# A change to a kernel

A Trainium2 kernel in raw Bass. Each change is traced through the code before it is run; then its result is given, and at the end why.

## The inputs

From the reference program:

~~~python
kernel_name = 'mk_xattn_ffn_d2_seqx_r4_e6f02d'
~~~

The reference program's inputs, by name, type and shape:

~~~text
x: float32 [64, 128, 512]
ctx_2048: float32 [64, 128, 512]
L0_ffn_w_up: float32 [1024, 512]
L0_ffn_w_down: float32 [512, 1024]
L1_ffn_workspace: float32 [16, 512]
L1_ffn_compete_w: float32 [16, 512]
L1_ffn_compete_b: float32 [16]
L1_ffn_write_w: float32 [512, 512]
L1_ffn_write_b: float32 [512]
L1_ffn_in_proj_w: float32 [1536, 512]
L1_ffn_in_proj_b: float32 [1536]
L1_ffn_out_proj_w: float32 [512, 512]
L1_ffn_out_proj_b: float32 [512]
L1_ffn_ig_w: float32 [1, 512]
L1_ffn_ig_b: float32 [1]
L1_ffn_norm_pre_w: float32 [512]
L1_ffn_norm_post_w: float32 [512]
~~~

## The kernel

This version passes the check below. Parts that the changes do not touch are left out, as marked.

~~~python
from contextlib import ExitStack
import concourse.bass as bass
from concourse import mybir
F32 = mybir.dt.float32
BF16 = mybir.dt.bfloat16
ALU = mybir.AluOpType
ACT = mybir.ActivationFunctionType
AX = mybir.AxisListType
def at_least(eng, sem, count):
    if isinstance(count, int) and count <= 0:
        return
    assert isinstance(count, int) or count.min_val >= 1
    eng.wait_ge(sem, count)
class Held:
    def __init__(self, eng, passed):
        self.eng, self.passed = eng, passed
    def wait_ge(self, sem, count):
        self.eng.wait_ge(sem, count)
        if not isinstance(count, int):
            self.eng.sem_inc(self.passed, 1)
class Semaphores:
    def __init__(self, nc, prefix, stack):
        self.nc, self.prefix, self.handles = nc, prefix, []
        stack.callback(self.clear)
    def __call__(self, name):
        self.handles.append(self.nc.alloc_semaphore(self.prefix + name))
        return self.handles[-1]
    def clear(self):
        self.nc.clear_and_free_semaphores(self.handles)
        self.nc.all_engine_barrier()
class Step:
    GROUPS, SLOTS = 128, 3
    def __init__(self, turn, k):
        self.turn, self.k = turn, k
    def exists(self, ahead):
        return not isinstance(self.turn, int) or 0 <= self.k + ahead < self.GROUPS
    def group(self, ahead):
        return self.turn * 6 + (self.k + ahead)
    def batch(self, ahead):
        return self.turn * 3 + (self.k + ahead) // 2
    def half(self, ahead):
        return (self.k + ahead) % 2
    def slot(self, ahead):
        return (self.k + ahead) // 2 % self.SLOTS
    def lap(self, ahead):
# ... lines 46 to 59 stand in the diff
    def __init__(self, nc, st, w_upT, w_downT, heads_out, recips, hadamard):
        def sb(name, shape, dt):
            return st.enter_context(nc.sbuf_tensor("w_" + name, shape, dt))
        sem = Semaphores(nc, "w_", st)
        KU, KD = w_upT.shape[0] // 128, w_downT.shape[0] // 128
        NU, ND = w_upT.shape[1], w_downT.shape[1]
        assert KU * NU == KD * ND
        self.N = KU * NU
        self.up_rows = w_upT.rearrange("(k p) n -> p k n", p=128)
        self.down_rows = w_downT.rearrange("(k p) n -> p k n", p=128)
        self.C1, self.RI = float(KU * 128) ** -0.5, float(KD * 128) ** -0.5
        self.rows = heads_out.rearrange("(b g) (j r) m -> b (g j) r m", g=2, r=32)
        self.recips, self.hadamard = recips, hadamard
        self.up, self.down = sb("up_ternary", [128, KU, NU], BF16), sb("down_ternary", [128, KD, ND], BF16)
        self.coef = sb("coef", [128, 2], F32)
        self.identf, self.identb = sb("identf", [128, 128], F32), sb("identb", [128, 128], BF16)
        self.had = sb("had", [128, 384], F32)
        self.sums, self.recip = sb("sums", [128, 4, 32], F32), sb("recip", [128, 4, 32], F32)
        self.rows_in = [[sb(f"{n}{i}", [128, 512], F32) for i in range(3)] for n in ("first_in", "second_in", "third_in")]
        self.sums_loaded, self.recips_stored = ([sem(f"{n}{i}") for i in range(4)] for n in ("sums_loaded", "recips_stored"))
        self.x_loaded, self.o_loaded, self.r_loaded = ([sem(f"{n}{i}") for i in range(4)] for n in ("x_loaded", "o_loaded", "r_loaded"))
        self.recip_done = sem("recip_done")
    def recip_rows(self, b):
        return self.recips[b].rearrange("(h o p) m -> h o (p m)", h=8, o=1).to_broadcast([8, 16, 512])
def attention0(nc, x, ctx, ctxT, ident, heads_out, ffn):
    B, C, M = x.shape
    D = 16
    H = C // D
    G = 4
    GROUPS = B * H // G
    NT = M // 128
    KROW = 6 * D
    KALL = KROW + 2
    EPS = 1e-5
    NB = Step.SLOTS
    SCALE = float(D) ** -0.5
    assert GROUPS == Step.GROUPS
    with ExitStack() as st:
        def sb(name, shape, dt):
# ... lines 99 to 165 left out
            elif s.exists(-back):
                pe.wait_ge(exp_done, s.group(-back) * SCORES + (before if before < TURN else before - 1) + 1)
        @block.sync
        def _(sp):
            held = Held(sp, sp_passed)
            def load_weights(j):
                c = j % 4
                src = ffn.up_rows[:, c:c + 1, :] if j % 8 < 4 else ffn.down_rows[:, 2 * c:2 * c + 2, :]
                sp.dma_start(w_in[:, c, :].rearrange("p (k n) -> p k n", k=src.shape[1]), src).then_inc(w_loaded[c], 16)
            def step(s):
                if 119 <= s.k:
                    sp.wait_ge(w_sums_done, s.k - 118)
                    load_weights(s.k - 115)
                if s.k == 117:
                    for j in range(4):
                        load_weights(j)
                    for p in range(2):
                        sp.wait_ge(out_stored[p], 16 * 4)
                    for b in range(4):
                        sp.dma_start(ffn.sums[:, b, :], ffn.rows[b, :, 16, :].rearrange("h (p m) -> h p m", m=32)).then_inc(ffn.sums_loaded[b], 16)
                if s.half(8) == 0 and s.exists(8):
                    b, i = s.batch(8), s.slot(8)
                    at_least(held, q_split_done, b - (NB - 1))
                    at_least(held, k_split_done, b - (NB - 1))
                    at_least(held, v_done, b - (NB - 1))
                    sp.dma_start(x_in[i][:, :], by_channel(x[b])).then_inc(x_loaded[i], 16)
                    sp.dma_start(c_in[i][:, :], by_channel(ctx[b])).then_inc(c_loaded[i], 16)
                    sp.dma_start(cT_in[i][:, :].rearrange("p (t c) -> p t c", t=NT), ctxT[b].rearrange("(t p) c -> p t c", p=128)).then_inc(cT_loaded[i], 16)
                if s.k == -7:
                    sp.dma_start(identf[:, :], ident).then_inc(ident_loaded, 16)
                    sp.dma_start(had[:, 0:128], ffn.hadamard).then_inc(ident_loaded, 16)
                if s.half(4) == 0 and s.exists(4):
                    b, i = s.batch(4), s.slot(4)
                    if s.k != -4:
                        held.wait_ge(q_split_done, b + 1)
                    held.wait_ge(k_split_done, b + 1)
                    at_least(held, scores_filled, (b - (NB - 1)) * (2 * SCORES))
                    if s.k != -4:
                        for n, part in enumerate((0, 0, 1, 1, 0, 2)):
# ... lines 205 to 211 stand in the diff
            sp.wait_ge(q_split_done, B)
            sp.wait_ge(k_split_done, B)
            sp.wait_ge(v_done, B)
            for b in range(FIRST):
                sp.dma_start(ffn.rows_in[0][b][:, :], x[b]).then_inc(ffn.x_loaded[b], 16)
                sp.dma_start(ffn.rows_in[1][b][:, :], ffn.rows[b, :, 0:16, :]).then_inc(ffn.o_loaded[b], 16)
                sp.wait_ge(ffn.recips_stored[b], 16)
                sp.dma_start(ffn.rows_in[2][b][:, :], ffn.recip_rows(b)).then_inc(ffn.r_loaded[b], 16)
            for j in range(12, 16):
                sp.wait_ge(w_ternary_done, j - 11)
                load_weights(j)
            for i in range(2):
                sp.wait_ge(out_stored[i], 16 * GROUPS // 2)
        @block.gpsimd
        def _(pool):
            pool.memset(neg_half[:, :], -0.5).then_inc(preset, 1)
            pool.wait_ge(preset, 1)
            pool.memset(V[0][:, :, :, D:2 * D], 1.0).then_inc(preset, 1)
            pool.wait_ge(preset, 2)
            held = Held(pool, pool_passed)
            LINKS = 9
            def step(s):
                if s.half(6) == 0 and s.exists(6):
                    b, i = s.batch(6), s.slot(6)
                    def link(n, ins):
                        ins.then_inc(pool_chain, 1)
                        held.wait_ge(pool_chain, b * LINKS + n)
                    held.wait_ge(moments_done, b + 1)
                    link(1, pool.tensor_scalar(var_eps[:, :], mean_var[:, i, 1:2], 1.0, EPS, ALU.mult, ALU.add))
                    if s.k == -4:
                        pool.wait_ge(q_split_done, 1)
                    link(2, pool.tensor_tensor(rstd[:, :], var_eps[:, :], neg_half[:, :], ALU.pow))
                    if s.k == -6:
                        pool.sem_inc(pool_chain, 4)
                if s.half(6) == 0 and s.exists(6) and s.k != -6:
                    b, i = s.batch(6), s.slot(6)
                    link(3, pool.tensor_scalar(z[:, :], x_in[i][:, :], mean_var[:, i, 0:1], rstd[:, :], ALU.subtract, ALU.mult))
                    at_least(held, Q_loaded[i], s.lap(6) * 96)
                    q = q_split[:, i]
                    link(4, pool.tensor_scalar(q[:, 0, :], z[:, :], 1.0, 0.0, ALU.mult, ALU.add))
                    link(5, pool.tensor_tensor(rest[:, 0, :], z[:, :], q[:, 0, :], ALU.subtract))
                    link(6, pool.tensor_scalar(q[:, 1, :], rest[:, 0, :], 1.0, 0.0, ALU.mult, ALU.add))
                    pool.tensor_tensor(q[:, 2, :], rest[:, 0, :], q[:, 1, :], ALU.subtract).then_inc(q_split_done, 1)
                    held.wait_ge(q_split_done, b + 1)
                if s.half(5) == 0 and s.exists(5):
                    b, i = s.batch(5), s.slot(5)
                    def link(n, ins):
                        ins.then_inc(pool_chain, 1)
                        held.wait_ge(pool_chain, b * LINKS + n)
                    held.wait_ge(c_loaded[i], s.lap(5) * 16 + 16)
                    at_least(held, K_loaded[i], s.lap(5) * 96)
                    k = k_split[:, i]
                    link(7, pool.tensor_scalar(k[:, 0, :], c_in[i][:, :], 1.0, 0.0, ALU.mult, ALU.add))
                    link(8, pool.tensor_tensor(rest[:, 1, :], c_in[i][:, :], k[:, 0, :], ALU.subtract))
                    link(9, pool.tensor_scalar(k[:, 1, :], rest[:, 1, :], 1.0, 0.0, ALU.mult, ALU.add))
                    pool.tensor_tensor(k[:, 2, :], rest[:, 1, :], k[:, 1, :], ALU.subtract).then_inc(k_split_done, 1)
                    held.wait_ge(k_split_done, b + 1)
                if s.k == -3:
                    for i in range(1, NB):
                        pool.memset(K[i][KROW:KALL, :, :], 1.0).then_inc(preset, 1)
                        pool.wait_ge(preset, 1 + 2 * i)
                        pool.memset(V[i][:, :, :, D:2 * D], 1.0).then_inc(preset, 1)
                        pool.wait_ge(preset, 2 + 2 * i)
                if s.half(3) == 0 and s.exists(3):
                    b, i = s.batch(3), s.slot(3)
                    held.wait_ge(cT_loaded[i], s.lap(3) * 16 + 16)
# ... lines 278 to 284 stand in the diff
            pool.tensor_tensor(w_root[:, :], w_scale[:, 1:2], w_half[:, :], ALU.pow).then_inc(w_root_done, 1)
        @block.vector
        def _(dve):
            held = Held(dve, dve_passed)
            def step(s):
                if s.exists(2):
                    g, p = s.group(2), s.half(2)
                    for u in range(2 * G):
                        dve.wait_ge(max_filled, g * (2 * G) + (u + 1))
                        dve.tensor_reduce(neg_max[:, p, 2 * u:2 * u + 2], max_ps[u % 2][:, :, :], AX.X, ALU.max,
                                          negate=True).then_inc(max_taken, 1)
                    dve.wait_ge(max_taken, g * (2 * G) + 2 * G)
                    at_least(dve, max_turned, g - 1)
                    dve.tensor_copy(max_parts[:, p, 0:G * NT], neg_max[:, p, :]).then_inc(max_hi_done, 1)
                    dve.wait_ge(max_hi_done, g + 1)
                    dve.tensor_tensor(max_parts[:, p, G * NT:2 * G * NT], neg_max[:, p, :], max_parts[:, p, 0:G * NT],
                                      ALU.subtract).then_inc(max_parts_done, 1)
                    dve.wait_ge(max_parts_done, g + 1)
                if s.half(7) == 0 and s.exists(7):
                    b, i = s.batch(7), s.slot(7)
                    dve.wait_ge(x_loaded[i], s.lap(7) * 16 + 16)
                    dve.bn_stats(stats[:, :], x_in[i][:, :]).then_inc(stats_done, 1)
                    at_least(dve, q_split_done, b - (NB - 1))
                    held.wait_ge(stats_done, b + 1)
                    dve.bn_aggr(mean_var[:, i, :], stats[:, :]).then_inc(moments_done, 1)
                    dve.wait_ge(moments_done, b + 1)
                if s.k == -7:
                    q = q_split[:, 0]
                    dve.wait_ge(pool_chain, 2)
                    dve.tensor_scalar(z[:, :], x_in[0][:, :], mean_var[:, 0, 0:1], rstd[:, :], ALU.subtract, ALU.mult).then_inc(first_chain, 1)
                    dve.wait_ge(first_chain, 1)
                    dve.tensor_copy(q[:, 0, :], z[:, :]).then_inc(first_chain, 1)
                    dve.wait_ge(first_chain, 2)
                    dve.tensor_tensor(rest[:, 0, :], z[:, :], q[:, 0, :], ALU.subtract).then_inc(first_chain, 1)
                    dve.wait_ge(first_chain, 3)
                    dve.tensor_copy(q[:, 1, :], rest[:, 0, :]).then_inc(first_chain, 1)
                    dve.wait_ge(first_chain, 4)
                    dve.tensor_tensor(q[:, 2, :], rest[:, 0, :], q[:, 1, :], ALU.subtract).then_inc(q_split_done, 1)
                if s.k == -5:
                    dve.memset(K[0][KROW:KALL, :, :], 1.0).then_inc(first_ones, 1)
                    dve.wait_ge(ident_loaded, 32)
                    dve.tensor_copy(identb[:, :], identf[:, :]).then_inc(ident_ready, 1)
                    dve.tensor_copy(had[:, 128:256], had[:, 0:128]).then_inc(ident_ready, 1)
                    dve.tensor_scalar(had[:, 256:384], had[:, 0:128], -1.0, None, ALU.mult).then_inc(ident_ready, 1)
                    dve.memset(w_ones[:, :], 1.0).then_inc(ident_ready, 1)
                if 118 <= s.k:
                    j = s.k - 118
                    dve.wait_ge(w_loaded[j % 4], j // 4 * 16 + 16)
                    dve.tensor_reduce(w_sums[:, j // 4, j % 4:j % 4 + 1], w_in[:, j % 4, :], AX.X, ALU.add,
                                      apply_absolute_value=True).then_inc(w_sums_done, 1)
                if 119 <= s.k < 119 + FIRST:
# ... lines 336 to 342 stand in the diff
            dve.tensor_scalar(w_scale[:, :], w_total[:, :], 1.0 / (128 * ffn.N), 1e-5, ALU.mult, ALU.max).then_inc(w_scale_done, 1)
            dve.wait_ge(w_scale_done, 1)
            dve.reciprocal(w_inv[:, :], w_scale[:, :]).then_inc(w_inv_done, 1)
            dve.wait_ge(w_inv_done, 1)
            for j in range(8):
                i, c = j // 4, j % 4
                dst = ffn.up[:, c, :] if i == 0 else ffn.down[:, 2 * c:2 * c + 2, :].rearrange("p k n -> p (k n)")
                dve.wait_ge(w_loaded[c], i * 16 + 48)
                dve.tensor_scalar(w_in[:, c, :], w_in[:, c, :], w_inv[:, i:i + 1], ROUND, ALU.mult, ALU.add).then_inc(w_rounded, 1)
                dve.wait_ge(w_rounded, j + 1)
                dve.tensor_scalar(w_in[:, c, :], w_in[:, c, :], ROUND - 1.0, ROUND + 1.0, ALU.max, ALU.min).then_inc(w_clipped, 1)
                dve.wait_ge(w_clipped, j + 1)
                dve.tensor_scalar(dst, w_in[:, c, :], ROUND, None, ALU.subtract).then_inc(w_ternary_done, 1)
            dve.tensor_scalar(w_step[:, :], w_scale[:, :], ffn.C1 * ffn.RI ** 0.5, None, ALU.mult).then_inc(w_step_done, 1)
            dve.wait_ge(w_step_done, 1)
            dve.tensor_scalar(w_floor[:, :], w_step[:, 0:1], 127.0e5 ** 0.5, None, ALU.mult).then_inc(w_floor_done, 1)
            dve.wait_ge(w_floor_done, 1)
            dve.reciprocal(ffn.coef[:, 0:1], w_floor[:, :]).then_inc(w_coef_done, 1)
            dve.wait_ge(w_root_done, 1)
            dve.tensor_scalar(ffn.coef[:, 1:2], w_step[:, 0:1], w_root[:, :], 1.0, ALU.mult, ALU.mult).then_inc(w_coef_done, 1)
            dve.wait_ge(w_coef_done, 2)
            dve.wait_ge(w_ternary_done, 8)
        @block.tensor
        def _(pe):
            def step(s):
                for k in range(SCORES):
                    if s.exists(0):
                        g, i = s.group(0), s.slot(0)
                        if k == 0 and s.k == 0:
                            pe.wait_ge(preset, 2 * NB)
                            pe.wait_ge(first_ones, 1)
                        if k == 0:
                            pe.wait_ge(max_rows_in_Q[s.half(0)], s.pair(0) * 32 + 32)
                        wait_ring(pe, s, use_of(k))
                        h, n = s.half(0) * G + k // NT, k % NT * 128
                        pe.matmul(ring(s, use_of(k))[:, :], K[i][:, h, n:n + 128], Q[i][:, h, :],
                                  start=True, stop=True).then_inc(scores_filled, 1)
                    if s.exists(1) and k == TURN - 1:
                        g, p = s.group(1), s.half(1)
                        pe.wait_ge(max_parts_done, g + 1)
                        if s.k == -1:
                            pe.wait_ge(ident_ready, 4)
                        wait_ring(pe, s, TURN)
                        pe.transpose(turned(s), max_parts[:, p, :], identb[:, :]).then_inc(max_turned, 1)
                    if s.exists(2) and k % 2 == 1:
                        g, i, u = s.group(2), s.slot(2), k // 2
                        if u == 0 and s.half(2) == 0:
                            pe.wait_ge(Q_loaded[i], s.lap(2) * 96 + 96)
                            pe.wait_ge(K_loaded[i], s.lap(2) * 96 + 96)
                        at_least(pe, max_taken, g * (2 * G) + (u - 1))
                        h = s.half(2) * G + u // 2
                        for j in range(2):
                            m = (u % 2 * 2 + j) * 128
                            last = pe.matmul(max_ps[u % 2][:, j, :], Q[i][0:KROW, h, m:m + 128], K[i][0:KROW, h, :],
                                             start=True, stop=True)
                        last.then_inc(max_filled, 1)
                    if s.k == 126 and k == 6:
                        pe.wait_ge(w_sums_done, 8)
                        pe.wait_ge(max_taken, GROUPS * 2 * G)
                        pe.matmul(max_ps[0][:, 0, 0:8], w_ones[:, :], w_sums[:, :, :].rearrange("p i j -> p (i j)"),
                                  start=True, stop=True).then_inc(w_total_filled, 1)
                    if s.exists(-1) and k % NT == NT - 1:
                        g, i, p, t = s.group(-1), s.slot(-1), s.half(-1), k // NT
                        if t == 0:
                            pe.wait_ge(exp_done, g * SCORES + SCORES)
                            pe.wait_ge(v_done, s.batch(-1) + 1)
                            at_least(pe, out_copied, g)
                        for j in range(G):
# ... lines 411 to 417 stand in the diff
                for k in range(SCORES):
                    if s.exists(0):
                        g, p = s.group(0), s.half(0)
                        if k < NT:
                            at_least(act, pv_done, (g - 2) * NT + (k + 1))
                        act.wait_ge(scores_filled, g * SCORES + (k + 1))
                        act.activation(P[p][k // NT][:, k % NT, :], ring(s, use_of(k))[:, :], ACT.Exp, scale=SCALE).then_inc(exp_done, 1)
                    if s.exists(-2) and k == 1:
                        g, p = s.group(-2), s.half(-2)
                        act.wait_ge(pv_done, g * NT + NT)
                        at_least(act, out_stored[p], s.pair(-2) * 16)
                        act.activation(out_sb[:, p, :], pv_ps[:, :], ACT.Copy).then_inc(out_copied, 1)
                    if s.exists(-2) and k == 3:
                        g, p = s.group(-2), s.half(-2)
                        act.wait_ge(out_copied, g + 1)
                        act.dma_start(heads_out[g], out_sb[:, p, :]).then_inc(out_stored[p], 16)
                    if s.exists(1) and k == TURN - 1:
                        g, p = s.group(1), s.half(1)
                        act.wait_ge(max_turned, g + 1)
                        at_least(act, max_rows_in_Q[p], s.pair(1) * 32)
                        act.activation(max_rows[:, p, :], turned(s), ACT.Copy).then_inc(max_rows_done, 1)
                    if s.exists(1) and k == TURN:
                        g, p, i = s.group(1), s.half(1), s.slot(1)
                        act.wait_ge(max_rows_done, g + 1)
                        for t in range(2):
                            act.dma_start(Q[i][KROW + t:KROW + t + 1, p * G:(p + 1) * G, :],
                                          max_rows[t * G * NT:(t + 1) * G * NT, p, :]).then_inc(max_rows_in_Q[p], 16)
# ... lines 445 to 451 stand in the diff
    def exists(self, back):
        return not isinstance(self.turn, int) or 0 <= self.k - back < self.n
    def batch(self, back):
        return self.turn * 8 + (self.k - back)
    def slot(self, back, slots):
        return (self.k - back) % slots
# ... lines 458 to 471 stand in the diff
    CK = C // 128
    up, down, coef = ffn.up, ffn.down, ffn.coef
    I = up.shape[2]
    IK = I // 128
    C1 = float(C) ** -0.5
    EPS = 1e-5
    rows, recips = ffn.rows, ffn.recips
    identf, identb, had = ffn.identf, ffn.identb, ffn.had
    sums, recip = ffn.sums, ffn.recip
    sums_loaded, recips_stored, recip_done = ffn.sums_loaded, ffn.recips_stored, ffn.recip_done
    with ExitStack() as st:
        def sb(name, shape, dt):
            return st.enter_context(nc.sbuf_tensor("b_" + name, shape, dt))
        sem = Semaphores(nc, "b_", st)
        x_in, o_in, r_in = (first + [sb(n, [128, C], F32)] for first, n in zip(ffn.rows_in, ("x_in3", "o_in3", "r_in3")))
        scaled = sb("scaled", [128, C], F32)
        x1 = sb("x1", [128, 8, C], F32)
        stats, mean_var = sb("stats", [128, 6], F32), sb("mean_var", [128, 8, 2], F32)
        var_eps, rstd = sb("var_eps", [128, 8], F32), sb("rstd", [128, 8], F32)
        shift = sb("shift", [128, 8], F32)
        neg_half = sb("neg_half", [128, 1], F32)
        z, za, zb = sb("z", [128, 2, C], F32), sb("za", [128, C], F32), sb("zb", [128, 2, C], F32)
        zT = [sb(f"zT{i}", [128, CK, 128], F32) for i in range(2)]
        amax1, v1, mul1 = sb("amax1", [128, 8], F32), sb("v1", [128, 8], F32), sb("mul1", [128, 8], F32)
        ek, kd = sb("ek", [128, 8], F32), sb("kd", [128, 8], F32)
        amax2, v2, mul2, out_mul = sb("amax2", [128, 8], F32), sb("v2", [128, 8], F32), sb("mul2", [128, 8], F32), sb("out_mul", [128, 8], F32)
        rnd1, q1 = sb("rnd1", [128, C], F32), sb("q1", [128, 2, C], BF16)
        q1T = [sb(f"q1T{i}", [128, CK, 128], BF16) for i in range(2)]
        relu, sq = sb("relu", [128, I], F32), sb("sq", [128, 2, I // 2], F32)
        ua = sb("ua", [128, I], F32)
        u = [sb(f"u{i}", [128, IK, 128], F32) for i in range(2)]
        rnd2, q2 = sb("rnd2", [128, 2, I], F32), sb("q2", [128, 2, I], BF16)
        q2T = [sb(f"q2T{i}", [128, IK, 128], BF16) for i in range(2)]
        x2 = sb("x2", [128, 2, C], F32)
        def ps(name, shape, dt):
            return st.enter_context(nc.psum_tensor("b_" + name, shape, dt))
        zT_ps, t1_ps = ps("zT_ps", [128, CK, 128], F32), ps("t1_ps", [128, C], F32)
        qT_ps, hT_ps = ps("qT_ps", [128, IK, 128], BF16), ps("hT_ps", [128, IK, 128], F32)
        t2_ps, out_ps = ps("t2_ps", [128, I], F32), ps("out_ps", [128, C], F32)
# ... lines 511 to 523 left out
        def _(sp):
# ... lines 525 to 540 left out
            def step(t):
# ... lines 542 to 551 left out
            pipeline(sp, B, 7, step, lead=10, ahead=4)
# ... lines 553 to 555 left out
        def _(pool):
# ... lines 557 to 559 left out
            def step(t):
# ... lines 561 to 597 left out
            pipeline(pool, B, 3, step, lead=10)
        @block.vector
        def _(dve):
# ... lines 601 to 606 left out
            def step(t):
# ... lines 608 to 687 left out
            pipeline(dve, B, 7, step, lead=10, ahead=4)
        @block.tensor
        def _(pe):
            def step(t):
# ... lines 692 to 719 left out
                if t.exists(6):
                    b, i = t.batch(6), t.slot(6, 2)
                    pe.wait_ge(q2_done, b + 1)
                    pe.wait_ge(q1T_done, min(b + 4, B) if isinstance(b, int) else b + 4)
# ... lines 724 to 742 left out
            pipeline(pe, B, 8, step, lead=10)
        @block.scalar
        def _(act):
            def step(t):
# ... lines 747 to 802 left out
            pipeline(act, B, 5, step, lead=10)
# ... lines 804 to 851 left out
def causal_attention(nc, x, ctx, ctxT, ident, after, causal_cols, x_out, w):
# ... lines 853 to 858 left out
    with ExitStack() as st:
# ... lines 860 to 902 left out
        def _(sp):
# ... lines 904 to 908 left out
            def step(t):
# ... lines 910 to 938 left out
            pipeline(sp, B, 5, step, ahead=16)
# ... lines 940 to 942 left out
        def _(pool):
# ... lines 944 to 949 left out
            def step(t):
# ... lines 951 to 987 left out
            pipeline(pool, B, 5, step, ahead=8)
        @block.vector
        def _(dve):
# ... lines 991 to 995 left out
            def step(t):
# ... lines 997 to 1070 left out
            pipeline(dve, B, 5, step, ahead=8)
        @block.tensor
        def _(pe):
# ... lines 1074 to 1076 left out
            def step(t):
                for c in range(CK):
# ... lines 1079 to 1102 left out
                    if t.exists(3) and c == 0:
                        b = t.batch(3)
                        pe.wait_ge(v_loaded[t.slot(3, 4)], t.lap(3, 4) * 16 + 16)
                        pe.wait_ge(qT_done, min(b + 2, B) if isinstance(b, int) else b + 2)
# ... lines 1107 to 1125 left out
            pipeline(pe, B, 5, step)
        @block.scalar
        def _(act):
            act.wait_ge(const_in, 48)
            def step(t):
                for c in range(CK):
                    if t.exists(3) and c % 2 == 1:
                        b, i = t.batch(3), t.slot(3, 2)
                        act.wait_ge(pT_filled, b * CK + c + 1)
                        act.activation(PT[i][:, c * G:(c + 1) * G, :], pT_ps[1][:, :, :], ACT.Copy).then_inc(pT_odd_done, 1)
                    if t.exists(1) and c == 2:
                        b, i = t.batch(1), t.slot(1, 2)
                        act.wait_ge(qT_filled, b + 1)
                        at_least(act, s_filled, (b - 1) * CK)
                        act.activation(qT[i][:, :, :], bank_a[:, :, :], ACT.Copy).then_inc(qT_done, 1)
                    if t.exists(2):
                        b, i = t.batch(2), t.slot(2, 2)
                        act.wait_ge(bias_done, b * CK + c + 1)
                        if c == 0:
                            at_least(act, pT_filled, (b - 1) * CK)
                            at_least(act, total_done, b - 3)
                        for g in range(G):
                            h = c * G + g
                            act.activation(P[:, i, h, :], s_ps[:, c % 2, g // 2, g % 2 * 128:g % 2 * 128 + 128], ACT.Exp, scale=SCALE, bias=bias[:, i, h:h + 1],
                                           accum_out=sums[:, t.slot(2, 4), h:h + 1]).then_inc(exp_done, 1)
                        if c == CK - 1:
                            at_least(act, masked_v_done, b - 3)
                            act.activation(masked[:, t.slot(2, 4), :], bias[:, i, :], ACT.Exp, bias=cols[:, 1:2]).then_inc(masked_done, 1)
            pipeline(act, B, 5, step)
class Unit:
    UNITS = 16
    def __init__(self, q, k, back):
        self.q, self.k = q, k - back
    def exists(self):
        return not isinstance(self.q, int) or 0 <= self.k < self.UNITS
    def n(self):
        return self.q * 4 + self.k
    def pair(self):
        return self.k % 2
    def second(self):
        return self.k % 4 >= 2
    def turn(self):
        return self.q + self.k // 4
# ... lines 1169 to 1180 stand in the diff
    S, K, H = 16, 4, 8
    D = C // H
    CK = C // 128
    NB = 8
    EPS, NORM_EPS = 1e-6, 1e-5
    SCALE = float(D) ** -0.5
    FAR = 3.0e38
    with ExitStack() as st:
        def sb(name, shape, dt=F32):
            return st.enter_context(nc.sbuf_tensor("d_" + name, shape, dt))
        def ps(name, shape, dt=F32):
            return st.enter_context(nc.psum_tensor("d_" + name, shape, dt))
        sem = Semaphores(nc, "d_", st)
        identf, cw_in, cw, pre_col, cb_col, bias_cols = w.identf, w.cw_in, w.cw, w.pre_col, w.cb_col, w.bias_cols
        write_sb, wk_sb, wv_sb, wq_sb, wo_sb = w.weights
        write_b_row, post_row, out_b_parts, ones_rows, neg_half = w.write_b_row, w.post_row, w.out_b_parts, w.ones_rows, w.neg_half
        X, x_ms, x_r, z_part, z_square = w.X, w.x_ms, w.x_r, w.z_part, w.z_square
        stats, moments, var_eps, rstd = w.stats, w.moments, w.var_eps, w.rstd
        lg, chosen, WT, vd, ws_in, y = w.lg, w.chosen, w.WT, w.vd, w.ws_in, w.y
        bq_wide, ws_first, junk2 = w.bq_wide, w.ws_first, w.junk2
        XT = [sb(f"XT{i}", [128, CK, NB, 128]) for i in range(2)]
        junk, x_sq = sb("junk", [128, C], BF16), sb("x_sq", [128, NB])
        lt = sb("lt", [128, 256])
        lr = sb("lr", [128, NB, S])
        lg_out = sb("lg_out", [128, 136])
        top, neg_top = sb("top", [128, 8]), sb("neg_top", [128, 1])
        is_top, e_top, w_raw, w_top = sb("is_top", [128, 128]), sb("e_top", [128, 128]), sb("w_raw", [128, 128]), sb("w_top", [128, 128])
        w_sum, w_inv = sb("w_sum", [128, 1]), sb("w_inv", [128, 1])
        g = sb("g", [128, 2, C])
        gT = sb("gT", [128, CK, NB, S])
        ws_sum, ws_sq, ws_ms, ws_r = sb("ws_sum", [128, C]), sb("ws_sq", [128, 1]), sb("ws_ms", [128, 1]), sb("ws_r", [128, 1])
        ws = [sb(f"ws{i}", [128, C]) for i in range(2)]
        ws_base = [ws_in, sb("ws_base1", [128, C])]
        wsT = sb("wsT", [128, CK, 128])
        kd = sb("kd", [128, CK, NB, S])
        s_bias = sb("s_bias", [128, NB, CK, 2 * S])
        A = sb("A", [128, CK, NB, CK, 2 * S])
        sc = sb("sc", [128, 2, 512])
        sc_max, sc_exp = sb("sc_max", [128, 2, 32]), sb("sc_exp", [128, 2, 512])
# ... lines 1220 to 1241 left out
        (ws_sq_done, ws_ms_done, ws_r_done, ws_done, ws_base_done, wsT_filled, wsT_done, kv_filled, kd_done, vd_done, bias_filled,
         bias_done, a_filled, a_done) = map(
            sem, ("ws_sq_done", "ws_ms_done", "ws_r_done", "ws_done", "ws_base_done", "wsT_filled", "wsT_done", "kv_filled",
                  "kd_done", "vd_done", "bias_filled", "bias_done", "a_filled", "a_done"))
        (sc_filled, sc_done, sc_max_done, sc_sub_done, sc_exp_done, sc_sum_done, sc_inv_done, att_done, attT_filled, attT_done) = map(
            sem, ("sc_filled", "sc_done", "sc_max_done", "sc_sub_done", "sc_exp_done", "sc_sum_done", "sc_inv_done", "att_done",
                  "attT_filled", "attT_done"))
        (vo_filled, vo_done, xb_filled, y_done, y_sq_done, y_ms_done, y_r_done, final_done) = map(
            sem, ("vo_filled", "vo_done", "xb_filled", "y_done", "y_sq_done", "y_ms_done", "y_r_done", "final_done"))
        sp_passed, pool_passed, dve_passed = sem("sp_passed"), sem("pool_passed"), sem("dve_passed")
        block = st.enter_context(nc.Block())
        USES = ([(xT_done, NB, i) for i in range(NB)] + [(lt_done, 1, 0), (lr_done, 1, 0), (lg_done, 1, 0), (wT_done, 1, 0)]
                + [(g_done, 2, i) for i in range(2)] + [(gT_done, 2, i) for i in range(2)]
                + [(ws_sum_done, 1, 0), (wsT_done, 1, 0), (kd_done, 1, 0), (vd_done, 2, 1)]
                + [(a_done, 2 * CK, i) for i in (2, 3, 6, 7)])
        (U_XT, U_LT, U_L, U_LG, U_WT, U_G, U_GT, U_WR, U_WST, U_K, U_V, U_A) = (0, 8, 9, 10, 11, 12, 14, 16, 17, 18, 19, 20)
        assert len(USES) % 3 == 0
        def bank(pe, u, use):
            if use >= 3:
                s, per, i = USES[use - 3]
                at_least(pe, s, u.n() * per + (i + 1))
            else:
                s, per, i = USES[use - 3 + len(USES)]
                at_least(pe, s, (u.n() - 1) * per + (i + 1))
            return F[use % 3]
        @block.sync
        def _(sp):
            held = Held(sp, sp_passed)
            for i in range(4):
                sp.sem_inc(out_stored[i], 16)
            sp.sem_inc(out_ready, 2)
            def step(f, u, after):
                if u.exists() and u.second():
                    i = u.pair()
                    def load_first(b):
                        held.wait_ge(out_stored[b % 4], u.eight() * 32 + (b // 4 * 16 + 16))
                        sp.dma_start(x_first[:, b % 4, :], x[u.eight() * NB + b]).then_inc(x_first_loaded[b % 4], 16)
                    def store(b):
                        held.wait_ge(out_ready, u.eight() * NB + (b + 3))
                        sp.dma_start(x_out[u.eight() * NB + b], x_first[:, b % 4, :]).then_inc(out_stored[b % 4], 16)
# ... lines 1282 to 1288 stand in the diff
                            store(b - 1)
                        if 3 <= b < NB - 1:
                            load_first(b + 1)
                    store(NB - 1)
            units(sp, step)
            for i in range(4):
                sp.wait_ge(out_stored[i], 16 + 16 * B // 4)
        @block.gpsimd
        def _(pool):
            held = Held(pool, pool_passed)
            def rms(sq, ms, r, ms_done, r_done, count, cols):
                pool.tensor_scalar(ms, sq, 1.0 / C, EPS, ALU.mult, ALU.add).then_inc(ms_done, 1)
                held.wait_ge(ms_done, count)
                pool.tensor_tensor(r, ms, neg_half[:, 0:cols], ALU.pow).then_inc(r_done, 1)
                held.wait_ge(r_done, count)
            def step(f, u, after):
                if f.exists() and not f.second() and f.k != 0:
                    e = f.eight()
                    held.wait_ge(moments_done, e * NB + NB)
                    pool.tensor_scalar(var_eps[:, :], moments[:, :, 1], 1.0, NORM_EPS, ALU.mult, ALU.add).then_inc(eps_done, 1)
                    held.wait_ge(eps_done, e + 1)
                    at_least(held, z_done, e * NB)
                    pool.tensor_tensor(rstd[:, :], var_eps[:, :], neg_half[:, :], ALU.pow).then_inc(rstd_done, 1)
                    held.wait_ge(rstd_done, e + 1)
                    n = f.n()
                    at_least(held, x_ms_done, n)
                    pool.tensor_tensor(z_part[:, :], moments[:, :, 1], rstd[:, :], ALU.mult).then_inc(z_part_done, 1)
                    held.wait_ge(z_part_done, e + 1)
                    pool.tensor_tensor(z_square[:, :], z_part[:, :], rstd[:, :], ALU.mult).then_inc(z_square_done, 1)
                    held.wait_ge(z_square_done, e + 1)
                    at_least(held, lr_done, n)
                    pool.tensor_scalar(x_ms[:, :], z_square[:, :], 1.0, EPS, ALU.mult, ALU.add).then_inc(x_ms_done, 1)
                    held.wait_ge(x_ms_done, n + 1)
                    pool.tensor_tensor(x_r[:, :], x_ms[:, :], neg_half[:, :], ALU.pow).then_inc(x_r_done, 1)
                    held.wait_ge(x_r_done, n + 1)
                if f.exists() and f.second():
                    n = f.n()
                    held.wait_ge(x_sq_done, f.eight() * NB + NB)
                    at_least(held, lr_done, n)
# ... lines 1328 to 1352 left out
            def add_first(u, b):
                m = u.eight() * NB + b
                held.wait_ge(final_done, u.n() * NB + (b + 1))
                held.wait_ge(x_first_loaded[b % 4], (u.eight() * 2 + (b // 4 + 1)) * 16)
# ... lines 1357 to 1366 left out
            units(pool, step)
        @block.vector
        def _(dve):
            held = Held(dve, dve_passed)
            LINKS = 6
            def moments_of(f, half):
                e = f.eight()
                dve.wait_ge(x_loaded[f.pair()][half], f.turn() * 64 + 64)
# ... lines 1375 to 1382 left out
            def step(f, u, after):
# ... lines 1384 to 1410 left out
                def final(b):
                    m = u.n() * NB + b
                    dve.wait_ge(y_r_done, m + 1)
                    if u.second():
                        dve.wait_ge(out_ready, u.eight() * NB + (b + 1))
# ... lines 1416 to 1419 left out
                def normalise(batches):
                    dve.wait_ge(rstd_done, f.eight() + 1)
# ... lines 1422 to 1424 left out
                first = f.exists() and not f.second() and f.k != 0
                if first:
# ... lines 1427 to 1429 left out
                if first:
# ... lines 1431 to 1527 left out
            units(dve, step)
        @block.tensor
        def _(pe):
            pe.wait_ge(const_ready, 10)
            def step(f, u, after):
# ... lines 1533 to 1570 left out
                if f.exists():
# ... lines 1572 to 1574 left out
                    for b in range(NB):
                        if not f.second():
                            pe.wait_ge(z_done, f.eight() * NB + (b + 1))
# ... lines 1578 to 1637 left out
                if f.exists():
                    if isinstance(n, int) and n == 0:
# ... lines 1640 to 1682 left out
            units(pe, step)
        @block.scalar
        def _(act):
            act.wait_ge(small_in, 16 * (7 + 2 * NB))
            def step(f, u, after):
# ... lines 1688 to 1702 left out
                if f.exists() and f.second():
                    n, i, m = f.n(), f.pair(), f.eight() * NB
# ... lines 1705 to 1757 left out
                if f.exists():
# ... lines 1759 to 1761 left out
                    if f.second():
                        act.wait_ge(x_sq_done, f.eight() * NB + NB)
# ... lines 1764 to 1788 left out
            units(act, step)
# ... lines 1790 to 1842 left out
~~~

## The check

Each version is built for the chip and then run in the instruction-level simulator with its race detector on. The run must end, and the outputs must be finite and agree with the reference within bounds. A version can fail by a data race, a semaphore race, a deadlock, NaN or inf, wrong values, a read of memory that it has not written, or a refusal by the build. The simulator fills memory that was never written with NaN and refuses most reads of bytes that still belong to an earlier tile.

## Change 1, to the kernel above

~~~diff
--- before.py
+++ after.py
@@ -46,14 +46,8 @@
         return self.turn + (self.k + ahead) // 6
     def pair(self, ahead):
         return self.turn * 3 + (self.k + ahead) // 2
-def run_steps(eng, first, loop_from, loop_to, last, body):
-    assert (loop_to - loop_from) % 6 == 0
-    for k in range(first, loop_from):
-        body(Step(0, k))
-    with eng.Fori(0, (loop_to - loop_from) // 6) as turn:
-        for k in range(6):
-            body(Step(turn, loop_from + k))
-    for k in range(loop_to, last + 1):
+def run_steps(eng, first, last, body):
+    for k in range(first, last + 1):
         body(Step(0, k))
 ROUND = 1.5 * 2.0 ** 23
 class FfnState:
@@ -205,7 +199,7 @@
                             sp.dma_start(Q[i][n * D:(n + 1) * D, :, :], q_split[:, i, part, :]).then_inc(Q_loaded[i], 16)
                     for n, part in enumerate((0, 1, 0, 1, 2, 0)):
                         sp.dma_start(K[i][n * D:(n + 1) * D, :, :], k_split[:, i, part, :]).then_inc(K_loaded[i], 16)
-            run_steps(sp, -8, 2, 116, 126, step)
+            run_steps(sp, -8, 126, step)
             for b in range(FIRST):
                 sp.wait_ge(ffn.recip_done, b + 1)
                 sp.dma_start(ffn.recips[b], ffn.recip[:, b, :]).then_inc(ffn.recips_stored[b], 16)
@@ -278,7 +272,7 @@
                     at_least(held, pv_done, (b - (NB - 1)) * (2 * NT))
                     pool.tensor_scalar(V[i][:, :, :, 0:D], cT_in[i][:, :].rearrange("p (t h d) -> p t h d", t=NT, d=D), 1.0, 0.0,
                                        ALU.mult, ALU.add).then_inc(v_done, 1)
-            run_steps(pool, -6, 4, 118, 126, step)
+            run_steps(pool, -6, 126, step)
             pool.memset(w_half[:, :], 0.5).then_inc(preset, 1)
             pool.wait_ge(preset, 1 + 2 * NB)
             pool.wait_ge(w_scale_done, 1)
@@ -336,7 +330,7 @@
                     b = s.k - 119
                     dve.wait_ge(ffn.sums_loaded[b], 16)
                     dve.reciprocal(ffn.recip[:, b, :], ffn.sums[:, b, :]).then_inc(ffn.recip_done, 1)
-            run_steps(dve, -7, 1, 115, 125, step)
+            run_steps(dve, -7, 125, step)
             dve.wait_ge(w_total_filled, 1)
             dve.tensor_reduce(w_total[:, :], max_ps[0][:, 0, 0:8].rearrange("p (i j) -> p i j", i=2), AX.X, ALU.add).then_inc(w_total_done, 1)
             dve.wait_ge(w_total_done, 1)
@@ -411,7 +405,7 @@
                             last = pe.matmul(pv_ps[32 * j:32 * j + 32, :], V[i][:, t, p * G + j, :], P[p][j][:, t, :],
                                              start=(t == 0), stop=(t == NT - 1))
                         last.then_inc(pv_done, 1)
-            run_steps(pe, -2, 2, 122, 128, step)
+            run_steps(pe, -2, 128, step)
         @block.scalar
         def _(act):
             def step(s):
@@ -445,7 +439,7 @@
             act.wait_ge(q_split_done, 1)
             for n, part in enumerate((0, 0, 1, 1, 0, 2)):
                 act.dma_start(Q[0][n * D:(n + 1) * D, :, :], q_split[:, 0, part, :]).then_inc(Q_loaded[0], 16)
-            run_steps(act, -1, 4, 124, 129, step)
+            run_steps(act, -1, 129, step)
 class At:
     def __init__(self, turn, k, n):
         self.turn, self.k, self.n = turn, k, n
@@ -458,14 +452,7 @@
     def lap(self, back, slots):
         return self.turn * (8 // slots) + (self.k - back) // slots
 def pipeline(eng, n, depth, body, lead=8, ahead=0):
-    assert n % 8 == 0 and depth <= lead + 1
-    turns = (n - ahead - lead) // 8
-    for k in range(lead):
-        body(At(0, k, n))
-    with eng.Fori(0, turns) as turn:
-        for k in range(lead, lead + 8):
-            body(At(turn, k, n))
-    for k in range(lead + 8 * turns, n + depth):
+    for k in range(n + depth):
         body(At(0, k, n))
 def ternary_ffn(nc, x, ffn, x_out):
     B, T, C = x.shape
@@ -1169,12 +1156,7 @@
     def eight(self):
         return self.turn() * 2 + self.pair()
 def units(eng, body):
-    for k in range(2):
-        body(Unit(0, k, 0), Unit(0, k, 1), Unit(0, k, -1))
-    with eng.Fori(0, 3) as q:
-        for k in range(2, 6):
-            body(Unit(q, k, 0), Unit(q, k, 1), Unit(q, k, -1))
-    for k in range(14, 17):
+    for k in range(Unit.UNITS + 1):
         body(Unit(0, k, 0), Unit(0, k, 1), Unit(0, k, -1))
 def workspace_ffn(nc, x, w, x_out):
     B, T, C = x.shape
@@ -1282,7 +1264,7 @@
                     for b in range(4):
                         load_first(b)
                     for b in range(NB):
-                        if not isinstance(u.q, int):
+                        if u.eight() < 6:
                             held.wait_ge(y_done, u.n() * NB + (b + 1))
                             sp.dma_start(X[i][:, b, :], x[(u.eight() + 2) * NB + b]).then_inc(x_loaded[i][b // 4], 16)
                         if b >= 1:
~~~

### Trace

1. Hunks in order.
 - `run_steps` loses its `Fori`; every `Step` now has `turn` 0 and k from `first` to `last`.
 - The sync call becomes -8..126. It touches x_in, c_in, cT_in, Q, K and the loaded semaphores.
 - The gpsimd call becomes -6..126 (q_split, k_split, V, pool_chain).
 - The vector call becomes -7..125 (max_parts, stats, w_sums).
 - The tensor call becomes -2..128 (score ring, max_ps, pv_ps).
 - The scalar call becomes -1..129 (P, out_sb, max_rows, Q rows from KROW).
 - `pipeline` runs `At(0, k, n)` for k in 0..n+depth-1; `lead` and `ahead` stay as unused parameters.
 - `units` runs k in 0..16 with q 0.
 - The reload guard in the workspace sync engine becomes `u.eight() < 6`.

2. Does the unrolled `Step` visit the same groups? The old sync schedule was -8..1, then 19 turns of 6 covering 2..115, then 116..126. A turn-t body at k=2+r had `group` = 6t+2+r+ahead, and the new k=2+6t+r gives the same number. The other engines: gpsimd (118-4)/6=19 turns, 4..117; vector 1..114; tensor (122-2)/6=20 turns, 2..121; scalar 4..123. Each then continues to the same last step. The set and the order are unchanged.

3. Do slots, halves and laps agree? Take k=62, ahead 0. Old tensor: t=10, k=2, group 62, half 0, slot 2//2%3=1, lap 10+0=10, pair 30+1=31. New: half 0, slot 31%3=1, lap 62//6=10, pair 31. With ahead 8, sync at k=62 was also t=10, k=2: batch 30+5=35, slot 5%3=2, lap 10+10//6=11. New: batch 35, slot 35%3=2, lap 70//6=11. The period of 6 steps is 3 batches, one lap of SLOTS, so this holds everywhere.

4. `exists` was always true inside a loop and now tests 0..127. Could a test now skip something? Sync's largest loop k was 115, and 115+8=123. Gpsimd: 117+6=123. Vector: 114+7=121. Tensor: 121+2=123, and at k=2 the back step is group 1. Scalar: 123+1=124, and at k=4 back 2 is group 2. Every printed test is true over the old loop ranges.

5. Can an equality on `s.k` now fire on another step, or stop firing? Inside loops s.k was only 2..7 on sync, 4..9 on gpsimd, 1..6 on vector, 2..7 on tensor, 4..9 on scalar. The printed tests are -7, -5, -4, -3, -6, -1, 0, 117, 118 and above, 119 and above, 126. The ones at 117 and beyond lie past 115 on sync and past 114 on vector, and 126 lies past 121 on tensor. None lay within a loop, and each fires once, at its old place. `load_weights(s.k - 115)` runs for 119..126, j=4..11, after j=0..3 at 117; 12..15 follow. Unchanged.

6. `Held.wait_ge` increments `passed` only for a register count, so sp_passed, pool_passed and dve_passed are now never raised. Is anyone waiting on them? No printed line waits on any of them; they are created and handed to `Held`. The increment came after the wait on the same engine, so it did not guard the following access either; the wait itself does. `clear` on a semaphore at zero removes nothing that is needed. Lines 99-165 and other parts are left out, so an unseen waiter cannot be examined.

7. `at_least` with integers: for counts at or below 0 it issues nothing. Inside the old loops the assertion `count.min_val >= 1` held, so each such wait had a positive count and now is issued with the same integer. Example: sync at k=2, batch(8)=5, q_split_done wait 5-2=3, both before and after. Gpsimd at k=4: s.batch(6)=5, pool_chain 5*9+1=46. Before it, batches 0..4 left 45: batch 0 has links 1 and 2, the extra 4, and links 7..9, which is 9. The chain still matches.

8. Are immediate counts larger than any issued before? The final steps were already unrolled: tensor at 127 waits exp_done 127*16+16=2048, and scalar the same size for scores_filled. Q_loaded tops at 22*96=2112 for slot 0, waited on in tensor's tail at k=124. The middle integers are all below these.

9. `pipeline`: n=64, since GROUPS=B*H/G=128 with 8 heads and G=4. Lead 10, ahead 4: turns=(64-14)//8=6, loop 10..57, tail from 58. New k=0..n+depth-1 has the same order. Lead 10, ahead 0: 6 turns, the same. Lead 8, ahead 16: 5 turns, loop 8..47, tail from 48. Lead 8, ahead 8: 6 turns, loop 8..55. With turn 3, k=12, back 3: batch 24+9=33, slot(…,4)=1, lap 3*2+9//4=8. New k=36: batch 33, slot 1, lap 8. Equal. A look-ahead of 16 at 47 would give 63, still inside.

10. The `isinstance(b, int)` clamps: q1T_done wait was b+4 for register b. Now it is min(b+4, 64). In the loop with lead 10 and no ahead, the largest k is 57, back 6 gives b=51, wait 55, no clamp. For qT_done in the causal part, k up to 55 (lead 8, ahead 0: turns 7, loop 8..63) and back 3 gives b=60, wait 62. No clamp either. The counts are identical.

11. `units`: the old order was k=0,1, then q=0..2 with 2..5, i.e. 2..13, then 14..16. New 0..16. For q=1, k=4: n=8, turn 1+1=2, pair 0, second false, eight 4. New k=8: n 8, turn 2, eight 4. For q=2, k=3: n=11, second, eight 5; new 11: 3>=2, turn 2, pair 1, eight 5. `f.k != 0` is false only for unit 0 in both. `after` at k=15 is unit 16 and does not exist, as before.

12. The reload guard. Its old test, `not isinstance(u.q, int)`, held for u.n from 1 to 12; with `second` these are 2, 3, 6, 7, 10, 11, eight 0..5. New test: second units 14, 15 have eight 6, 7 and are excluded. Same six units. The largest source index is (5+2)*8+7=63, within B=64. Waits: y_done at u.n()*8+b+1, for n=11 up to 96. x_loaded[i][half] must reach turn*64+64: the initial load plus three reloads of 4*16 gives 256 for f.turn()=3. The old guard left unchanged would have skipped all reloads; the new one does not. For units 14 and 15 the `load_first` and `store` calls run as before.

13. `bank`: for u unit 1, uses below 3 wait (1-1)*per+i+1, a positive integer. For unit 0 it may be non-positive and is skipped by `at_least`, as in the old prologue. No bank choice depends on the loop form.

14. Does removing the loops remove an ordering between engines? Each `Fori` belonged to one engine's own stream and no printed line ties a barrier to it; every cross-engine edge is a semaphore wait, and these persist. Less branch time can change timing, but the waits set the order. The instruction stream grows to some tens of thousands; the Trainium skill prices instruction fetch in time and gives no refusal on length. No tensor grows.

15. Weighing: each replaced loop produces the same sequence of steps, indices and counts. The riskiest place is the X reload, closed by `if u.eight() < 6` selecting units 2, 3, 6, 7, 10, 11. What remains is an unseen type test or waiter in left-out lines, or a limit on program size. The forecast is a pass.

Verdict before the run: it passes the check (chance of passing: 89 in 100).

### Result

The version passed the check. It also gave the right result on a Trainium2 chip.

## Why change 1 passed

A near version deadlocked:

~~~text
DeadlockException: Deadlock detected!
simulate(): machine quiescent with 8 timeline(s) still parked — deadlock:
  Core 0: DVE is stuck at I-48403 (EventSemaphore, just before kernel.py:1361): d0_x_loaded0_0 (Sem104) is 64 and must be >= 128. Everything found on this core that adds to it has run; SP I-35715 (DMACopy, kernel.py:925) is the last in program order.
  Core 0: PE is stuck at I-51231 (EventSemaphore, just before kernel.py:1662): d_vd_done (Sem155) is 6 and must be >= 8. DVE I-48418 (TensorTensor, kernel.py:1506) would add 1, but comes 10 instructions after I-48403, where DVE is stuck; 25 more instructions would add to it.
[cut]
~~~

From that version to this one:

~~~diff
--- before.py
+++ after.py
@@ -1265,5 +1265,5 @@
                         load_first(b)
                     for b in range(NB):
-                        if not isinstance(u.q, int):
+                        if u.eight() < 6:
                             held.wait_ge(y_done, u.n() * NB + (b + 1))
                             sp.dma_start(X[i][:, b, :], x[(u.eight() + 2) * NB + b]).then_inc(x_loaded[i][b // 4], 16)
~~~

The code decides this case. Unrolling keeps each engine's order, indices and counts, because every `Fori` advanced by exactly one period (6, 8 or 4 steps). The place most easily broken is the X reload. Its old guard `not isinstance(u.q, int)` used the loop register as a stand-in for "not the last eights". With `units` unrolled, `u.q` is always the integer 0, so that test would be false everywhere.

The near version shows this. It differs only in keeping the old guard. DVE stopped with `d0_x_loaded0_0` at 64, needing 128, and everything found that adds to it had run. That fits `dve.wait_ge(x_loaded[f.pair()][half], f.turn() * 64 + 64)` at turn 1: the initial four loads give 4*16=64, and the reload worth the next 64 was never issued. PE's wait on `d_vd_done` (6, must be 8) is a consequence, since the DVE instruction that would add to it comes after the stuck one.

`u.eight() < 6` restores the reload for units 2, 3, 6, 7, 10 and 11, which are eights 0 to 5. The furthest source index is (5+2)*8+7=63, and at turn 3 the count is 64+3*64=256, as waited. Eights 6 and 7 have nothing further to load.

The trace in hindsight. The forecast was right. Step 12 decided it: it named the guard, said that the old one "would have skipped all reloads", and recounted the units, the last index 63 and the final count 256. The near version's message bears this out.

Step 8 has one false place: "tensor at 127 waits exp_done 127*16+16=2048". That wait is for group 127, under `s.exists(-1)`, so it is met at step 128; step 127 waits for group 126, 2032. Step 10 also has one: "k up to 55" for the causal tensor loop. Its own parenthesis gives the loop 8..63, and b=60 comes from k=63; the conclusion that nothing is clamped stands.

Steps 6 and 15 left open an unseen waiter on the `passed` semaphores or an unseen type test, and steps 14 and 15 a limit on program length. The simulator pass and the correct chip run settle these for this kernel.

To carry over. When hardware loops are unrolled into Python loops, find every test of the loop variable's type and work out which iterations it used to select; where the test would now skip work that they still need, replace it by a condition on the index that picks the same ones, then recount the waits fed by the guarded transfers.
